# A change to a kernel

A Trainium2 kernel in raw Bass. Each change is traced through the code before it is run; then its result is given, and at the end why.

## The inputs

The reference program's inputs, by name, type and shape:

~~~text
x: float32 [8, 512, 512]
ctx_1024: float32 [8, 120, 512]
L0_xattn_Wk: float32 [512, 512]
L0_xattn_Wv: float32 [512, 512]
L0_xattn_bv: float32 [512]
L0_xattn_Wq: float32 [512, 512]
L0_xattn_bq: float32 [512]
L0_xattn_Wo: float32 [512, 512]
L0_xattn_bo: float32 [512]
L0_ffn_Wg: float32 [512, 8]
L0_ffn_bg: float32 [8]
L0_ffn_W1: float32 [8, 512, 512]
L0_ffn_b1: float32 [8, 512]
L0_ffn_W2: float32 [8, 512, 512]
L0_ffn_b2: float32 [8, 512]
~~~

## The kernel

This version passes the check below. Parts that the changes do not touch are left out, as marked.

~~~python
import concourse.bass as bass
from concourse import mybir
from contextlib import ExitStack
F32 = mybir.dt.float32
F16 = mybir.dt.float16
I32 = mybir.dt.int32
ALU = mybir.AluOpType
ACT = mybir.ActivationFunctionType
AX = mybir.AxisListType
P = 128
D = 512
C = D // P
B = 8
S = 512
K = 120
E = 8
T = B * S
# ... lines 18 to 20 left out
NT = T // P
# ... lines 22 to 27 left out
NJ = (T + E * (P - 1)) // P
R = 8
LAG = 3
NE = 8
NEARLY_GROUPS = 4
NJL = NJ - NE
FIRST = NE + 3
NJTURN = (NJ - FIRST) // R
HI_ROW, LO_ROW = 64, 96
# ... lines 37 to 61 left out
def need(eng, sem, value):
    if not (isinstance(value, int) and value <= 0):
        eng.wait_ge(sem, value)
def wait_apart(eng, sem, value, waits):
    if isinstance(value, int):
        return need(eng, sem, value)
    eng.wait_ge(sem, value)
    eng.sem_inc(waits, 1)
class Count:
    def __init__(self, sem, base=0):
        self.sem, self.base, self.n = sem, base, 0
# ... lines 73 to 76 left out
    def value(self):
        return self.base + self.n
class Slot:
    def __init__(self, base, turn=0):
        self.base, self.i = base, turn
    def __add__(self, n):
        return Slot(self.base + n, self.i)
    def __sub__(self, n):
        return Slot(self.base - n, self.i)
    @property
    def j(self):
        return self.i * R + self.base
    @property
    def buf(self):
        return self.base % R
    @property
    def turn(self):
        return self.i + self.base // R
    @property
    def half(self):
        return self.base % 2
    @property
    def pair(self):
        return self.i * (R // 2) + self.base // 2
    @property
    def real(self):
        return not isinstance(self.j, int) or 0 <= self.j < NJ
def early(t):
    return isinstance(t.j, int) and t.j < NE
def is_tile(t):
    return not isinstance(t, int) or 0 <= t < NT
def build(nc, x, ctx_in, Wk, Wv, bv, Wq, bq, Wo, bo, Wg, bg, W1, b1, W2, b2, out):
# ... lines 109 to 111 left out
    hidden = nc.dram_tensor("hidden_blocks", (2 * C * P, P), F32, kind="Internal").ap()
    ctx = ExitStack()
    with ctx:
# ... lines 115 to 136 left out
        before = sb("strictly_before", [P, P], F16)
# ... lines 138 to 143 left out
        half = sb("minus_half", [P, NT])
# ... lines 145 to 185 left out
        jota = sb("tile_numbers", [P, NJ])
        eota = sb("expert_numbers", [P, E])
        table = sb("tile_table", [P, 4, NJ], I32)
        early_ex = sb("early_tile_experts", [P, NE], I32)
        early_q = sb("early_tiles_by_expert", [P, E])
        gelu_warm = sb("gelu_table_warmed", [P, 1])
        early_v = sb("early_table_scratch", [P, NE * E + 2 * NE])
# ... lines 193 to 230 left out
        ge_e = early_v[:, 0:NE * E].rearrange("p (j e) -> p j e", j=NE)
        tv_e = early_v[:, NE * E:NE * (E + 2)].rearrange("p (v j) -> p v j", v=2)
        def xn2_in_of(t):
            return xn2_early[t.half] if isinstance(t.j, int) and t.j < C else xn2_in[t.half]
        def hid_of(t):
            return hid_early if t.half and isinstance(t.j, int) and t.j < EARLY_HIDDEN else hid[t.half]
        def hid_turned_of(t):
            return hid_turned_early if t.half and isinstance(t.j, int) and t.j < EARLY_HIDDEN else hid_turned[t.half]
        def hid_in_of(t):
            return hid_in_early if t.half and isinstance(t.j, int) and t.j < EARLY_HIDDEN else hid_in[t.half]
# ... lines 241 to 311 left out
        hc_done = sem("hidden_copied")
        hw_in = [sem(f"hidden_written_{n}") for n in range(2)]
        hl_in = [sem(f"hidden_by_column_blocks_loaded_{n}") for n in range(2)]
# ... lines 315 to 357 left out
        def each_step(eng, step, first, end, head=None):
            for n in range(first, FIRST):
                step(Slot(n))
            with eng.Fori(0, NJTURN) as i:
                if head is not None:
                    head(i)
                for q in range(R):
                    step(Slot(FIRST + q, i))
            for n in range(FIRST + R * NJTURN, end):
                step(Slot(n))
        block = ctx.enter_context(nc.Block())
        @block.sync
        def _(sp):
            def chunked(w):
                return w.rearrange("(c p) n -> p c n", p=P)
            def load_expert(e, loaded):
                for m, w in enumerate((W1, W2)):
# ... lines 375 to 379 left out
            def load_group(n):
                g = n % NM
                need(sp, stats1, M * (n - NM + 1))
# ... lines 383 to 402 left out
            def load_x(t, u):
                need(sp, x1_done, 2 * t - 2 * U + 2)
# ... lines 405 to 428 left out
                load_last_expert(u)
            load_last_x(U - 1)
            for u in range(C, U):
                load_last_expert(u)
            sp.wait_ge(early_tabled, 4)
            def first_rows(j, n):
                return nc.values_load_multi_w_load_instructions(
                    table[0:1, 0, bass.ds(j, n)], engines=[mybir.EngineType.SP], min_val=0, max_val=DUMMY,
                    skip_runtime_bounds_check_because="the table holds rows of the spans or the dummy rows")[1]
            def load_rows(t, start):
                if early(t):
                    sp.wait_ge(x1_done, 2 * (NT - U + t.j) + 2)
                wait_apart(sp, out_sent[t.buf], 16 * t.turn, sp_waits)
                sp.dma_start(rrow[t.buf], routed[bass.ds(start, P), :]).then_inc(row_in[t.buf], 16)
            starts = dict(enumerate(first_rows(0, NE)))
            for u in range(U):
                sp.wait_ge(sent[u], 16 * ((NEARLY_GROUPS + 1 - u // G) // 2))
            sp.wait_ge(pad_out, 16 * (E + 1))
            def load_blocks(t, start):
                if isinstance(t.j, int) and t.j < 2:
                    sp.wait_ge(pv_done, G * ((b2_at + 2 * D - 1) // (2 * D) + 1))
                if isinstance(t.j, int) and t.j == C:
                    sp.wait_ge(tx_done, NT)
                if not (isinstance(t.j, int) and C <= t.j < C + 2):
                    wait_apart(sp, x2t_done, t.j - 1, sp_waits)
                loaded = xn2_first[t.j] if isinstance(t.j, int) and t.j < C else xn2_at[t.half]
                for q in range(C):
                    sp.dma_start(xn2_in_of(t)[32 * q:32 * (q + 1), :].rearrange("j (a w) -> j a w", a=C),
                                 routed[bass.ds(start, P), P * q:P * (q + 1)].rearrange("(a j) w -> j a w", a=C))\
                        .then_inc(loaded, 16)
            for n in range(2):
                load_blocks(Slot(n), starts[n])
                load_rows(Slot(n), starts[n])
            def write_hidden(t):
                wait_apart(sp, hc_done, t.j + 1, sp_waits)
                sp.dma_start(hidden[P * C * t.half:P * C * (t.half + 1), :].rearrange("(q p) w -> p q w", q=C),
                             hid_of(t).rearrange("p (q w) -> p q w", q=C)).then_inc(hw_in[t.half], 16)
            def load_hidden(t):
                if isinstance(t.j, int) and t.j == 1:
                    sp.wait_ge(pv_done, G * ((b2_at + 4 * D - 1) // (2 * D) + 1))
                wait_apart(sp, hw_in[t.half], 16 * t.pair + 16, sp_waits)
                wait_apart(sp, ht_done, t.j - 1, sp_waits)
                sp.dma_start(hid_in_of(t), hidden[P * C * t.half:P * C * (t.half + 1), :]
                             .rearrange("(r a) w -> r (a w)", a=C)).then_inc(hl_in[t.half], 16)
            def late_ready():
                sp.wait_ge(tabled, 4)
# ... lines 475 to 487 stand in the diff
                    load_blocks(t + 4, starts[(t + 4).base])
                if isinstance(t.j, int) and t.j == -1:
# ... lines 490 to 498 stand in the diff
            each_step(sp, step, -2, NJ, turn_rows)
        @block.gpsimd
        def _(pool):
            seq = Count(pool_seq)
            def link(ins):
                seq.inc(ins)
                pool.wait_ge(pool_seq, seq.value)
            nc.gpsimd.memset(ones_f[:, :], 1.0).then_inc(consts, 1)
            nc.gpsimd.memset(ones_h[:, :], 1.0).then_inc(consts, 1)
            nc.gpsimd.memset(half[:, :], -0.5).then_inc(consts, 1)
            nc.gpsimd.memset(key_bias, 0.0).then_inc(consts, 1)
            nc.gpsimd.memset(bias_rows, 0.0).then_inc(consts, 1)
            nc.gpsimd.iota(seen[:, 0, :], pattern=[[SPAN // P, E]], base=1, channel_multiplier=0,
                           allow_small_or_imprecise_dtypes=True).then_inc(consts, 1)
            link(nc.gpsimd.memset(ident[:, :], 0.0))
            nc.gpsimd.affine_select(out=ident[:, :], in_=ident[:, :], compare_op=ALU.not_equal, fill=1.0, base=0,
                                    pattern=[[-1, P]], channel_multiplier=1).then_inc(consts, 1)
            link(nc.gpsimd.memset(before[:, :], 1.0))
            nc.gpsimd.affine_select(out=before[:, :], in_=before[:, :], compare_op=ALU.is_gt, fill=0.0, base=0,
                                    pattern=[[1, P]], channel_multiplier=-1).then_inc(consts, 1)
            nc.gpsimd.memset(b_split[:, :], 0.0).then_inc(consts, 1)
            link(nc.gpsimd.memset(expert_hot[:, :], 0.0))
            link(nc.gpsimd.affine_select(out=expert_hot[:, :], in_=expert_hot[:, :], compare_op=ALU.not_equal, fill=1.0,
                                         base=-HI_ROW, pattern=[[-1, E]], channel_multiplier=1))
            nc.gpsimd.affine_select(out=expert_hot[:, :], in_=expert_hot[:, :], compare_op=ALU.not_equal, fill=1.0,
                                    base=-LO_ROW, pattern=[[-1, E]], channel_multiplier=1).then_inc(consts, 1)
            nc.gpsimd.iota(base_row[:, :], pattern=[[SPAN, E]], base=P, channel_multiplier=0,
                           allow_small_or_imprecise_dtypes=True).then_inc(consts, 1)
            nc.gpsimd.iota(first_pick[:, :], pattern=[[-1, E]], base=E, channel_multiplier=0,
                           allow_small_or_imprecise_dtypes=True).then_inc(consts, 1)
            nc.gpsimd.iota(jota[:, :], pattern=[[1, NJ]], base=0, channel_multiplier=0,
                           allow_small_or_imprecise_dtypes=True).then_inc(consts, 1)
            nc.gpsimd.iota(tile_p[:, :], pattern=[[0, 1]], base=0, channel_multiplier=1,
                           allow_small_or_imprecise_dtypes=True).then_inc(consts, 1)
            nc.gpsimd.iota(negj_p[:, :], pattern=[[0, 1]], base=-P - DUMMY, channel_multiplier=-P,
# ... lines 534 to 536 left out
            nc.gpsimd.affine_select(out=upto[:, :, :], in_=upto[:, :, :], compare_op=ALU.is_ge, fill=0.0, base=0,
# ... lines 538 to 540 left out
            nc.gpsimd.iota(eota[:, :], pattern=[[1, E]], base=0, channel_multiplier=0,
# ... lines 542 to 565 left out
            link(nc.gpsimd.tensor_tensor(rstd1[:, :], ve1[:, :], half[:, :], ALU.pow))
            link(nc.gpsimd.tensor_scalar(negm1[:, :], mv1[:, :, 0], -1.0, 0.0, ALU.mult, ALU.add))
            nc.gpsimd.tensor_scalar(za[:, :].rearrange("p (t e) -> p t e", t=NT)[:, :, E], negm1[:, :], 1.0, 0.0, ALU.mult,
                                    ALU.add).then_inc(scal1, 1)
            nc.gpsimd.tensor_tensor(nmr1[:, :], negm1[:, :], rstd1[:, :], ALU.mult).then_inc(scal1, 1)
            nc.gpsimd.tensor_tensor(std1[:, :], ve1[:, :], rstd1[:, :], ALU.mult).then_inc(scal1, 1)
            pool.wait_ge(pre_dve, copies("dve", J_GSUM))
            for c in range(C):
                nc.gpsimd.tensor_scalar(kvb[:, :, 0, P * c + K:P * (c + 1)],
                                        wg_mid[:, c:c + 1, 0:E].to_broadcast([P, B, E]), 1.0, 0.0, ALU.mult, ALU.add)\
                    .then_inc(gates_in, 1)
            pool.wait_ge(w_early[NEARLY - 2], 32)
            for e in range(E + 1):
                pool.dma_start(routed[SPAN * e:SPAN * e + P, :], pad_row).then_inc(pad_out, 16)
            pool.wait_ge(pre_act, copies("act", J_KB + 1))
            nc.gpsimd.tensor_scalar(bias_rows[0:1, :], key_bias[0:1, :], 1.0, 0.0, ALU.mult, ALU.add).then_inc(bias_parts, 1)
            for n in POOL_UNITS[NW:]:
                split(n)
            pool.wait_ge(pre_mm, NJOBS)
            pool.wait_ge(pre_dve, copies("dve"))
            link(nc.gpsimd.iota(ids, pattern=[[P, U]], base=0, channel_multiplier=1))
            def scale(c, n, g):
                gs = slice(G * g, G * (g + 1))
                wait_apart(pool, stats2, G * n + G, pool_waits)
                c.inc(nc.gpsimd.tensor_scalar(ve2[:, gs], sum_sq[:, gs], 1.0 / D, EPS, ALU.mult, ALU.add))
                wait_apart(pool, pool_seq, c.value, pool_waits)
                c.inc(nc.gpsimd.tensor_tensor(rows[:, gs, D + 1], ve2[:, gs], half[:, 0:G], ALU.pow))
                wait_apart(pool, pool_seq, c.value, pool_waits)
                c.inc(nc.gpsimd.tensor_scalar(rows[:, gs, D], z[:, gs, E], -1.0, 0.0, ALU.mult, ALU.add))
                c.inc(nc.gpsimd.tensor_scalar(negm2[:, gs], z[:, gs, E], 1.0, 0.0, ALU.mult, ALU.add))
                c.inc(nc.gpsimd.tensor_tensor(zs[:, :, :], z[:, gs, 0:E],
                                              rows[:, gs, D + 1].unsqueeze(2).to_broadcast([P, G, E]), ALU.mult))
                wait_apart(pool, pool_seq, c.value, pool_waits)
                nc.gpsimd.tensor_tensor(zl[:, :, :], zs[:, :, :], bg_bc[:, :].unsqueeze(1).to_broadcast([P, G, E]),
# ... lines 600 to 605 stand in the diff
                                                  rows[:, j, D + 1:D + 2], ALU.add, ALU.mult))
                wait_apart(pool, pool_seq, c.value, pool_waits)
            def route(n, g):
                wait_apart(pool, slotted, n + 1, pool_waits)
                for j in range(G * g, G * (g + 1)):
                    pool.indirect_dma_start(routed, bass.IndirectOffsetOnAxis(ap=slot_i[:, j:j + 1], axis=0),
                                            rows[:, j, :], None).then_inc(sent[j], 16)
            def renumber(c, i, g):
                gs = slice(G * g, G * (g + 1))
                for j in range(G * g, G * (g + 1)):
                    wait_apart(pool, sent[j], i * 16 + 16, pool_waits)
                c.inc(nc.gpsimd.tensor_scalar(ids[:, gs], ids[:, gs], float(P * U), 1.0, ALU.add, ALU.mult))
                wait_apart(pool, pool_seq, c.value, pool_waits)
            pool.wait_ge(ld["bg"], 16)
            pool.wait_ge(consts, NCONST)
            pool.wait_ge(b_in, 32)
            for row in (HI_ROW, LO_ROW):
                nc.gpsimd.tensor_scalar(b_split[row:row + E, :], b_stage[row:row + E, :], WSCALE, 1.0, ALU.mult, ALU.mult)\
                    .then_inc(b_high, 1)
            pool.wait_ge(b_high, 2)
            def residual(t):
                wait_apart(pool, row_in[t.buf], 16 * t.turn + 16, pool_waits)
                row = rrow[t.buf]
                x1_again = nc.gpsimd.tensor_scalar(row[:, 0:D], row[:, 0:D], row[:, D + 3:D + 4], row[:, D:D + 1],
                                                   ALU.mult, ALU.add)
                if early(t):
                    x1_again.then_inc(res_ready, 1)
                    return
                x1_again.then_inc(res_half, 1)
                ex = pool.value_load(table[0:1, 2, bass.ds(t.j, 1)], min_val=0, max_val=(E - 1) * D)
                wait_apart(pool, res_half, t.j + 1 - NE, pool_waits)
                nc.gpsimd.tensor_tensor(row[:, 0:D], row[:, 0:D], kv[:, bass.ds(ex + b2_at, D)],
                                        ALU.add).then_inc(res_ready, 1)
            def send(t):
                wait_apart(pool, out_done, t.j + 1, pool_waits)
                ids_of = bass.IndirectOffsetOnAxis(ap=rrow[t.buf][:, D + 2:D + 3].bitcast(I32), axis=0)
                pool.indirect_dma_start(out_rows, ids_of, rrow[t.buf][:, 0:D], None, bounds_check=T - 1,
                                        oob_is_err=False).then_inc(out_sent[t.buf], 16)
            def step(t):
                if t.real:
                    if isinstance(t.j, int) and t.j == NE:
                        pool.wait_ge(bc_done, E)
                    residual(t)
                if (t - 4).real:
                    if t.base == FIRST + 1:
                        for r in range(R):
                            pool.wait_ge(out_sent[r], 16)
                    send(t - 4)
            for g in range(2 * NTURN):
                scale(seq, g, g % 2)
# ... lines 656 to 663 stand in the diff
        @block.scalar
        def _(act):
            chunk_rows = "(c p) -> c p"
            act.dma_start(brow12[0:C, :], bq.rearrange(chunk_rows, p=P)).then_inc(ld["bias"], 16)
            act.dma_start(brow12[C:2 * C, :], bv.rearrange(chunk_rows, p=P)).then_inc(ld["bias"], 16)
            act.dma_start(brow12[2 * C:3 * C, :], bo.rearrange(chunk_rows, p=P)).then_inc(ld["bias"], 16)
            act.dma_start(wg_sb[:, :, :], Wg.rearrange("(c p) e -> p c e", p=P)).then_inc(ld["wg"], 16)
            def copy(n, dst, src, scale=1.0):
                assert jobs[n] in ("act", "both")
                act.wait_ge(pre_mm, n + 1)
                nc.scalar.activation(dst, src, ACT.Copy, scale=scale).then_inc(pre_act, 1)
            def high(n):
                if n >= GAP:
                    split_by(act, n - GAP)
                nc.scalar.activation(w_split[:, bass.ds(n * 2 * D, D)], wall[:, bass.ds((n + GAP) * D, D)],
                                     ACT.Copy, scale=WSCALE).then_inc(high_done, 1)
            for c in range(C):
                act.wait_ge(wkq_in[c], 32)
                for part, w in ((wk_split, wk_sb), (wq_split, wq_sb)):
                    nc.scalar.activation(part[:, 0, c, :], w[:, c, :], ACT.Copy, scale=WSCALE).then_inc(wkq_high, 1)
            for k in range(C):
                n = J_KQ + k
                copy(n, kq[:, 0, k, :], bank[n % 8][:, :], 1.0 / WSCALE)
            for b in range(B):
                n = J_CTX + b
                w = min(P, B * K - P * b)
                copy(n, ctxT[:, 0, :, P * b:P * b + w], bank[n % 8][:, 0:C * w].rearrange("p (c s) -> p c s", c=C))
            for k in range(C):
                n = J_WOT + k
                copy(n, woT[:, 0, k, :], bank[n % 8][:, :], WSCALE)
            act.dma_start(bo_bc, bo.partition_broadcast(P)).then_inc(ld["bo"], 16)
            act.dma_start(bg_bc[:, :], bg.partition_broadcast(P)).then_inc(ld["bg"], 16)
# ... lines 696 to 726 left out
            def normalise(t, j, turn):
                last = isinstance(t, int) and t >= NT - U
                act.wait_ge(x_last_in[j] if last else x_in[j], 16 if last else turn * 16 + 16)
                need(act, tx_done, t - 1)
# ... lines 731 to 733 left out
            def xT(t, j):
                act.wait_ge(tx_done, t + 1)
                need(act, s_done, t - 1)
                nc.scalar.activation(xnT[j % 2], bank[0][:, :].rearrange("p (c t) -> p c t", c=C),
                                     ACT.Copy).then_inc(xT_done, 1)
            def exp(t, j):
                act.wait_ge(s_read, 2 * t + 2)
                need(act, pt_done, t - 1)
                nc.scalar.activation(prob[j % 2], bank[2 + j % 2][:, 0:K], ACT.Exp, bias=negmax[:, j:j + 1],
                                     accum_out=rowsum[:, j:j + 1]).then_inc(exp_done, 1)
            def spread(t, j):
                act.wait_ge(x1_done, 2 * t + 2)
                need(act, stats2, t)
                nc.scalar.activation(squares[:, :], rows[:, j, 0:D], ACT.Square, bias=z[:, j, E:EM],
                                     accum_out=sum_sq[:, j:j + 1]).then_inc(stats2, 1)
            def step(k, j, turn):
# ... lines 750 to 760 left out
            step(-2, U - 2, -1)
            act.wait_ge(pre_mm, J_VG + 1)
            act.wait_ge(bias_parts, 2)
            step(-1, U - 1, -1)
            high_of(NEARLY - 1)
            act.wait_ge(pre_mm, NJOBS)
            for k in range(0, NT):
                step(k, k % U, k // U)
# ... lines 769 to 773 left out
                    high(n)
            def x2_high(t):
                act.wait_ge(x2t_done, t.j + 1)
                if isinstance(t.j, int) and t.j < 2:
                    act.wait_ge(low_done, shared(E * NW - 1 + t.j))
                need(act, h_done, t.j - 1)
                nc.scalar.activation(x2T[t.half][:, 0:C, :], xn2_turned.rearrange("p (c t) -> p c t", c=C),
                                     ACT.Copy).then_inc(x2h_done, 1)
            def copy_hidden(t):
                act.wait_ge(h_done, t.j + 1)
                if isinstance(t.j, int) and t.j == 1:
                    act.wait_ge(pv_done, G * ((b2_at + 5 * D - 1) // (2 * D) + 1))
                need(act, hw_in[t.half], 16 * t.pair)
                nc.scalar.activation(hid_of(t), bank[UP_BANK[t.half]][:, :], ACT.Copy, scale=1.0 / WSCALE).then_inc(hc_done, 1)
            def gelu(t):
                ex = act.value_load(table[0:1, 3, bass.ds(t.j, 1)], min_val=0, max_val=(E - 1) * C)
                act.wait_ge(ht_done, t.j + 1)
                for c in range(C):
                    nc.scalar.activation(hid_turned_of(t)[:, P * c:P * (c + 1)],
                                         hid_turned_of(t)[:, P * c:P * (c + 1)], ACT.Gelu,
                                         bias=b1_cols[:, :, :].rearrange("p e c -> p (e c)")[:, bass.ds(ex + c, 1)])\
                        .then_inc(g_done, 1)
            def g_high(t):
                act.wait_ge(g_done, C * t.j + C)
                need(act, y_done, t.j - 1)
                nc.scalar.activation(gelT[t.half][:, 0:C, :], hid_turned_of(t).rearrange("p (c t) -> p c t", c=C),
                                     ACT.Copy).then_inc(gh_done, 1)
            def copy_bias(n):
                act.wait_ge(bc_mm, n + 1)
                e = SPREAD_ORDER[n]
                nc.scalar.activation(kv[:, b2_at + D * e:b2_at + D * (e + 1)], bank[SPREAD_BANK[n % 3]][:, :], ACT.Copy,
                                     scale=1.0 / WSCALE).then_inc(bc_done, 1)
            def step_of(t):
# ... lines 807 to 813 stand in the diff
                    if t.j == 5:
                        act.wait_ge(x2t_done, C)
                    if t.j == NE:
                        act.wait_ge(gl_done, EARLY_HIDDEN)
                    for n in range(SPREADS[t.j][0]):
                        copy_bias(first + n)
                if (t - 2).real:
                    gelu(t - 2)
                    g_high(t - 2)
                if (t + 2).real:
                    x2_high(t + 2)
                if isinstance(t.j, int) and t.j in SPREADS:
                    for n in range(SPREADS[t.j][0], sum(SPREADS[t.j])):
                        copy_bias(first + n)
            x2_high(Slot(0))
            step(NT, 0, NTURN)
            nc.scalar.activation(gelu_warm[:, :], half[:, 0:1], ACT.Gelu)
            x2_high(Slot(1))
            step(NT + 1, 1, NTURN)
            copy_hidden(Slot(0))
            x2_high(Slot(2))
            step(NT + 2, 2, NTURN)
            copy_hidden(Slot(1))
            step(NT + 3, 3, NTURN)
            x2_high(Slot(3))
            copy_hidden(Slot(2))
# ... lines 840 to 847 stand in the diff
            seq = Count(dve_seq)
            def link(ins):
                seq.inc(ins)
                dve.wait_ge(dve_seq, seq.value)
            def ready(n):
                assert jobs[n] == "dve"
                dve.wait_ge(pre_mm, n + 1)
            def low_part(n, a, src, scale=1.0):
                assert jobs[n] == "both"
                dve.wait_ge(pre_act, copies("act", n))
                nc.vector.scalar_tensor_tensor(a[1], src, scale, a[0], ALU.mult, ALU.subtract).then_inc(pre_dve, 1)
            def moments_of_x(n):
                dve.wait_ge(xg_in[n % NM], 16 * (n // NM + 1))
                for u in range(M):
                    seq.inc(nc.vector.bn_stats(stats[:, u, :], xm[:, M * (n % NM) + u, :]))
                dve.wait_ge(dve_seq, seq.value)
                for u in range(M):
                    nc.vector.bn_aggr(mv1[:, M * n + u, :], stats[:, u, :]).then_inc(stats1, 1)
                dve.wait_ge(stats1, M * (n + 1))
            for c in range(C):
                for m, (part, w) in enumerate(((wk_split, wk_sb), (wq_split, wq_sb))):
                    dve.wait_ge(wkq_high, 2 * c + m + 1)
                    nc.vector.scalar_tensor_tensor(part[:, 1, c, :], w[:, c, :], WSCALE, part[:, 0, c, :], ALU.mult,
                                                   ALU.subtract).then_inc(wkq_low, 1)
            for k in range(C):
                n = J_KQ + k
                low_part(n, [kq[:, h, k, :] for h in range(2)], bank[n % 8][:, :], 1.0 / WSCALE)
            n = J_BIAS
            ready(n)
            nc.vector.tensor_copy(bcol[:, :], bank[n % 8][:, 0:3 * C]).then_inc(pre_dve, 1)
            dve.wait_ge(pre_dve, copies("dve", J_BIAS))
            n = J_GSUM
            ready(n)
# ... lines 881 to 978 left out
            def pT(t, j):
                dve.wait_ge(pt_done, t + 1)
                need(dve, pv_done, t - 1)
                nc.vector.tensor_copy(probT[j % 2], bank[4 + j % 2][0:K, 0:P]).then_inc(pT_done, 1)
            def mixed(c, t, j, turn):
# ... lines 984 to 989 left out
                need(dve, sent[j], 16 * turn)
                x_of = xs2[j] if isinstance(t, int) and t >= NT - U else xs[:, j, :]
                nc.vector.scalar_tensor_tensor(rows[:, j, 0:D], bank[6 + j % 2][:, :], rinv[:, j:j + 1],
                                               x_of, ALU.mult, ALU.add).then_inc(x1_done, 1)
            def step(c, k, j, turn, picks=True):
# ... lines 995 to 1004 left out
            def x2_turn(t):
                if isinstance(t.j, int) and t.j < C:
                    dve.wait_ge(xn2_first[t.j], 16 * C)
                else:
                    dve.wait_ge(xn2_at[t.half], 16 * C * (t.pair - C // 2) + 16 * C)
                need(dve, x2h_done, t.j)
                need(dve, x2l_done, t.j)
                nc.vector.transpose(xn2_turned.rearrange("p (c a j) -> p a c j", c=C, a=C),
                                    xn2_in_of(t).rearrange("p (a i c) -> p a c i", a=C, c=C)).then_inc(x2t_done, 1)
            def x2_low(t):
                dve.wait_ge(x2h_done, t.j + 1)
                nc.vector.tensor_tensor(x2T[t.half][:, C:2 * C, :], xn2_turned.rearrange("p (c t) -> p c t", c=C),
                                        x2T[t.half][:, 0:C, :], ALU.subtract).then_inc(x2l_done, 1)
            c = seq
            def summed(a):
                for s, sh in enumerate((1, 2, 4)):
                    link(nc.vector.tensor_tensor(a[:, s + 1, 4:], a[:, s, 4:], a[:, s, 4 - sh:4 - sh + E], ALU.add))
            def early_counts():
# ... lines 1023 to 1029 left out
                link(nc.vector.tensor_single_scalar(early_q[:, :], vrow[:, :], float(NE), ALU.min))
                link(nc.vector.scalar_tensor_tensor(early_q[:, :], cum[:, 3, 4:], float(NE), early_q[:, :], ALU.min,
                                                    ALU.subtract))
                link(nc.vector.scalar_tensor_tensor(vrow[:, :], vrow[:, :], -float(P), base_row[:, :], ALU.mult, ALU.add))
            def early_table():
                shape = [P, NE, E]
                link(nc.vector.tensor_tensor(ge_e[:, :, :], jota[:, 0:NE].unsqueeze(2).to_broadcast(shape),
                                             cum[:, 3:4, 4:].to_broadcast(shape), ALU.is_ge))
                link(nc.vector.tensor_reduce(tv_e[:, 0, :], ge_e[:, :, :], AX.X, ALU.add))
            def early_spans():
                shape = [P, NE, E]
# ... lines 1041 to 1045 left out
                nc.vector.scalar_tensor_tensor(table[:, 0, 0:NE], jota[:, 0:NE], float(P), tv_e[:, 1, :], ALU.mult,
                                               ALU.add).then_inc(early_tabled, 1)
                nc.vector.tensor_scalar(table[:, 1, 0:NE], tv_e[:, 0, :], float(E - 1), float(NW * 2 * D), ALU.min,
# ... lines 1049 to 1051 left out
                nc.vector.tensor_scalar(table[:, 3, 0:NE], tv_e[:, 0, :], float(E - 1), float(C), ALU.min,
                                        ALU.mult).then_inc(early_tabled, 1)
            for k in range(NT):
                step(c, k, k % U, k // U)
                if k == NT - 2:
                    x2_turn(Slot(0))
                if k == NT - 1:
                    x2_low(Slot(0))
# ... lines 1060 to 1072 left out
                if k == G * NEARLY_GROUPS + 11:
                    early_spans()
            def h_turn(t):
                dve.wait_ge(hl_in[t.half], 16 * t.pair + 16)
                if isinstance(t.j, int) and t.j == EARLY_HIDDEN + 1:
                    for u in range(U):
                        dve.wait_ge(sent[u], 16 * NTURN)
                need(dve, gl_done, t.j - 1)
                nc.vector.transpose(hid_turned_of(t).rearrange("p (c j a) -> p a c j", c=C, a=C),
                                    hid_in_of(t).rearrange("p (a i c) -> p a c i", a=C, c=C)).then_inc(ht_done, 1)
            def g_low(t):
                dve.wait_ge(gh_done, t.j + 1)
                nc.vector.tensor_tensor(gelT[t.half][:, C:2 * C, :], hid_turned_of(t).rearrange("p (c t) -> p c t", c=C),
                                        gelT[t.half][:, 0:C, :], ALU.subtract).then_inc(gl_done, 1)
            def finish(t):
                dve.wait_ge(y_done, t.j + 1)
                dve.wait_ge(res_ready, t.j + 1)
                nc.vector.scalar_tensor_tensor(rrow[t.buf][:, 0:D], bank[DOWN_BANK[t.half]][:, :], 1.0 / WSCALE,
                                               rrow[t.buf][:, 0:D], ALU.mult, ALU.add).then_inc(out_done, 1)
            step(c, NT, 0, NTURN, picks=False)
            low(E * NW - 1)
            x2_turn(Slot(1))
            pT(NT - 1, U - 1)
            pick_experts(c, 2 * NTURN - 2, 0)
            x2_low(Slot(1))
            place(c, 2 * NTURN - 2, 0)
            x2_turn(Slot(2))
            mixed(c, NT - 2, U - 2, NTURN - 1)
            x2_low(Slot(2))
            mixed(c, NT - 1, U - 1, NTURN - 1)
            x2_turn(Slot(3))
            x2_low(Slot(3))
            x2_turn(Slot(4))
# ... lines 1106 to 1120 stand in the diff
            link(nc.vector.tensor_single_scalar(ti[:, :], ti[:, :], P.bit_length() - 1, ALU.arith_shift_right))
# ... lines 1122 to 1134 stand in the diff
            link(nc.vector.scalar_tensor_tensor(late_ge[0:Q, :], eota[0:Q, :], late_col[:, 0, 0:1], vrow[0:Q, :],
                                                ALU.is_equal, ALU.mult))
            link(nc.vector.tensor_reduce(late_v[0:Q, 1:2], late_ge[0:Q, :], AX.X, ALU.add))
            link(nc.vector.scalar_tensor_tensor(late_col[:, 1, 0:1], late_v[0:Q, 0:1], float(DUMMY), late_v[0:Q, 1:2], ALU.add,
                                                ALU.add))
            link(nc.vector.transpose(late_row[:, :, :].rearrange("p v j -> p (v j)"),
                                     late_col[:, :, :].rearrange("p v j -> p (v j)")))
            nc.vector.tensor_scalar(table[0:1, 0, NE:NJ], late_row[0:1, 1, 0:NJL], 1.0, None, ALU.mult).then_inc(tabled, 1)
            for n, width in ((1, NW * 2 * D), (2, D), (3, C)):
# ... lines 1144 to 1161 stand in the diff
            PARTS = ((0, 0), (0, 1), (1, 0))
            def free(n):
                if n >= 8:
                    copied(pe, n - 8)
            pe.wait_ge(consts, 2)
            for _ in range(NWARM):
                mm(bank[7][:, 0:P], ones_h[:, :], ones_h[:, :], start=True, stop=True)
            for e in range(C):
                pe.wait_ge(wkq_high, 2 * e + 2)
                for u, v in ((0, 0), (1, 0), (0, 1)):
                    if u + v:
                        pe.wait_ge(wkq_low, 2 * e + 1 + v)
                    for k in range(C):
                        last = mm(bank[(J_KQ + k) % 8][:, :], wk_split[:, u, e, P * k:P * (k + 1)], wq_split[:, v, e, :],
                                  start=(e == 0 and u + v == 0), stop=(e == C - 1 and v == 1))
                        if e == C - 1 and v == 1:
                            last.then_inc(pre_mm, 1)
            pe.wait_ge(consts, NCONST)
            pe.wait_ge(ld["bias"], 48)
            n = J_BIAS
            nc.tensor.transpose(bank[n % 8][:, 0:3 * C], brow12[:, :], ident[0:3 * C, 0:3 * C]).then_inc(pre_mm, 1)
            pe.wait_ge(ld["wg"], 16)
            n = J_GSUM
            for e in range(C):
                last = mm(bank[n % 8][:, 0:E], ones_f[:, :], wg_sb[:, e, :], start=(e == 0), stop=(e == C - 1))
            last.then_inc(pre_mm, 1)
            for b in range(B):
                n = J_CTX + b
                free(n)
                if b in (0, 4, 7):
                    pe.wait_ge(ctx_in_at[(0, 4, 7).index(b)], 16)
                w = min(P, B * K - P * b)
# ... lines 1194 to 1302 left out
            def transpose_x(t, j):
                pe.wait_ge(xn_ready, t + 1)
                need(pe, xT_done, t)
# ... lines 1306 to 1316 left out
            def transpose_p(t, j):
                pe.wait_ge(exp_done, t + 1)
                need(pe, x1_done, 2 * t - 3)
                nc.tensor.transpose(bank[4 + j % 2][0:K, 0:P], prob[j % 2], ident[:, :]).then_inc(pt_done, 1)
            def mix(t, j, b):
                pe.wait_ge(pT_done, t + 1)
                need(pe, x1_done, 2 * t - 2)
# ... lines 1324 to 1335 left out
            def step(k, j, turn):
# ... lines 1337 to 1346 left out
            for k in range(NT - 2):
                step(k, k % U, k // U)
# ... lines 1349 to 1364 left out
            def up(t, ex):
                need(pe, hc_done, t.j - 1)
                pe.wait_ge(x2l_done, t.j + 1)
                product(bank[UP_BANK[t.half]][:, :], x2T[t.half], ex).then_inc(h_done, 1)
            def down(t, ex, hot=None):
                need(pe, out_done, t.j - 1)
                if early(t):
                    spread_row(bank[DOWN_BANK[t.half]][:, :], hot)
                pe.wait_ge(gl_done, t.j + 1)
                product(bank[DOWN_BANK[t.half]][:, :], gelT[t.half], ex + C * 2 * D, early(t)).then_inc(y_done, 1)
            def spread_bias(n):
                need(pe, bc_done, n - 2)
# ... lines 1377 to 1402 left out
            step(NT - 2, U - 2, NTURN - 1)
# ... lines 1404 to 1406 left out
            step(NT - 1, U - 1, NTURN - 1)
            ex_e += experts(2, 2)
            step(NT, 0, NTURN)
# ... lines 1410 to 1412 left out
            step(NT + 1, 1, NTURN)
            step(NT + 2, 2, NTURN)
# ... lines 1415 to 1432 left out
            for n in range(C + 1, NE):
# ... lines 1434 to 1440 left out
            late = experts(NE, FIRST - NE)
            for n in range(NE, FIRST):
                up(Slot(n), late[n - NE])
                for _ in range(SPREADS.get(n, (0, 0))[0]):
                    spread_bias(next(spreads))
                if n - LAG < NE:
                    down_early(n - LAG)
                else:
                    down(Slot(n - LAG), late[n - LAG - NE])
# ... lines 1450 to 1452 left out
            for n in range(FIRST, FIRST + R * NJTURN, R // 2):
                carried = steps(Slot(n - LAG), R // 2, carried)
            tail = FIRST + R * NJTURN
            ex = carried + experts(tail, NJ - tail)
            ups, downs = list(range(tail, NJ)), list(range(tail - LAG, NJ))
# ... lines 1458 to 1481 left out
~~~

## The check

Each version is built for the chip and then run in the instruction-level simulator with its race detector on. The run must end, and the outputs must be finite and agree with the reference within bounds. A version can fail by a data race, a semaphore race, a deadlock, NaN or inf, wrong values, a read of memory that it has not written, or a refusal by the build. The simulator fills memory that was never written with NaN and refuses most reads of bytes that still belong to an earlier tile.

## Change 1, to the kernel above

~~~diff
--- before.py
+++ after.py
@@ -475,13 +475,17 @@
                 for u in range(U):
                     sp.wait_ge(sent[u], 16 * NTURN)
             def step(t):
-                if t.real:
+                if t.real and not (isinstance(t.j, int) and 0 < t.j <= C):
                     write_hidden(t)
+                if isinstance(t.j, int) and t.j == C - 1:
+                    write_hidden(t + 1)
+                    load_hidden(t)
                 if isinstance(t.j, int) and t.j == NE - 3:
+                    late_ready()
+                    starts.update(enumerate(first_rows(NE, 1), NE))
+                    load_blocks(t + 3, starts[(t + 3).base])
                     load_hidden(t)
-                    late_ready()
-                    starts.update(enumerate(first_rows(NE, FIRST + 4 - NE), NE))
-                    load_blocks(t + 3, starts[(t + 3).base])
+                    starts.update(enumerate(first_rows(NE + 1, FIRST + 3 - NE), NE + 1))
                 if isinstance(t.j, int) and t.j == FIRST + R * NJTURN:
                     starts.update(enumerate(first_rows(t.j + 3, NJ - t.j - 3), t.j + 3))
                 if (t + 4).real and not (isinstance(t.j, int) and t.j in (0, 1, NE - 4)):
@@ -490,9 +494,12 @@
                     load_blocks(Slot(C), starts[C])
                 if (t + 3).real and not (isinstance(t.j, int) and t.j < -1):
                     load_rows(t + 3, starts[(t + 3).base])
-                if t.real and not (isinstance(t.j, int) and t.j == NE - 3):
+                if isinstance(t.j, int) and t.j in (1, C - 2):
+                    write_hidden(t + 1)
+                if t.real and not (isinstance(t.j, int) and t.j in (C - 1, NE - 3)):
                     load_hidden(t)
                 if isinstance(t.j, int) and t.j == 0:
+                    write_hidden(Slot(1))
                     load_blocks(Slot(C + 1), starts[C + 1])
             def turn_rows(i):
                 starts.update(enumerate(first_rows((Slot(FIRST + 3, i)).j, R + 1), FIRST + 3))
@@ -600,6 +607,8 @@
                                         ALU.add).then_inc(scal2, 1)
                 c.inc(nc.gpsimd.tensor_tensor(rows[:, gs, D + 3], ve2[:, gs], rows[:, gs, D + 1], ALU.mult))
                 if n == 2 * NTURN - 1:
+                    residual(Slot(0))
+                    residual(Slot(1))
                     pool.wait_ge(picked, n + 1)
                 for j in range(G * g, G * (g + 1)):
                     c.inc(nc.gpsimd.tensor_scalar(rows[:, j, 0:D], rows[:, j, 0:D], negm2[:, j:j + 1],
@@ -656,8 +665,7 @@
                 if g >= 2:
                     renumber(seq, g // 2 - 1, g % 2)
                 route(g, g % 2)
-            for n in range(3):
-                residual(Slot(n))
+            residual(Slot(2))
             each_step(pool, step, 3, NJ + 4)
             for r in range(R):
                 pool.wait_ge(out_sent[r], 16 * len(range(r, NJ, R)))
@@ -807,7 +815,7 @@
                 if isinstance(t.j, int) and t.j == EARLY_HIDDEN + 1:
                     for u in range(U):
                         act.wait_ge(sent[u], 16 * NTURN)
-                if t.real:
+                if t.real and not (isinstance(t.j, int) and t.j <= C):
                     copy_hidden(t)
                 if isinstance(t.j, int) and t.j in SPREADS:
                     first = sum(sum(SPREADS[k]) for k in SPREADS if k < t.j)
@@ -840,8 +848,10 @@
             x2_high(Slot(4))
             act.wait_ge(b1_in, 16)
             act.wait_ge(early_tabled, 4)
+            copy_hidden(Slot(3))
             gelu(Slot(0))
             g_high(Slot(0))
+            copy_hidden(Slot(4))
             each_step(act, step_of, 3, NJ + 2)
         @block.vector
         def _(dve):
@@ -1106,15 +1116,19 @@
             x2_low(Slot(4))
             h_turn(Slot(0))
             pick_experts(c, 2 * NTURN - 1, 1)
+            h_turn(Slot(1))
             g_low(Slot(0))
-            h_turn(Slot(1))
             place(c, 2 * NTURN - 1, 1)
             nc.vector.engine_nop().then_inc(pairs_counted, 1)
             x2_turn(Slot(5))
             g_low(Slot(1))
             h_turn(Slot(2))
+            finish(Slot(0))
             x2_low(Slot(5))
             x2_turn(Slot(6))
+            g_low(Slot(2))
+            h_turn(Slot(3))
+            finish(Slot(1))
             dve.wait_ge(counted, 1)
             end_row = ends
             link(nc.vector.scalar_tensor_tensor(ti[:, :], end_row, float(P - 1), base_row[:, :], ALU.add, ALU.subtract))
@@ -1122,13 +1136,11 @@
             link(nc.vector.tensor_tensor(cum[:, 0, 4:], ti[:, :], early_q[:, :], ALU.subtract))
             link(nc.vector.tensor_tensor(cum_of[:, :, :], cum[:, 0:1, 4:].to_broadcast([P, E, E]), upto[:, :, :], ALU.mult))
             link(nc.vector.tensor_reduce(cum[:, 3, 4:], cum_of[:, :, :], AX.X, ALU.add))
-            g_low(Slot(2))
-            finish(Slot(0))
             x2_low(Slot(6))
+            g_low(Slot(3))
             seq.inc(nc.vector.tensor_scalar(late_ge[:, :], cum[:, 3, 4:], tile_p[:, 0:1], None, ALU.is_le))
             link(nc.vector.tensor_tensor(vrow[:, :], cum[:, 3, 4:], cum[:, 0, 4:], ALU.subtract))
             seq.inc(nc.vector.tensor_reduce(late_col[:, 0, 0:1], late_ge[0:Q, :], AX.X, ALU.add))
-            h_turn(Slot(3))
             link(nc.vector.scalar_tensor_tensor(vrow[:, :], vrow[:, :], float(P), end_row, ALU.mult, ALU.add))
             seq.inc(nc.vector.tensor_scalar(late_v[0:Q, 0:1], late_col[:, 0, 0:1], float(E), negj_p[0:Q, 0:1], ALU.is_lt,
                                             ALU.mult))
@@ -1144,18 +1156,22 @@
                 nc.vector.tensor_scalar(table[0:1, n, NE:NJ], late_row[0:1, 0, 0:NJL], float(E - 1), float(width), ALU.min,
                                         ALU.mult).then_inc(tabled, 1)
             x2_turn(Slot(7))
+            h_turn(Slot(4))
+            x2_low(Slot(7))
             def step(t):
                 if (t - 4).real:
                     finish(t - 4)
                 if (t - 2).real:
                     g_low(t - 2)
+                if isinstance(t.j, int) and t.j == NE - 2:
+                    x2_turn(t + 2)
                 if (t - 1).real:
                     h_turn(t - 1)
                 if (t + 2).real:
                     x2_low(t + 2)
                 if (t + 3).real:
                     x2_turn(t + 3)
-            each_step(dve, step, 5, NJ + 4)
+            each_step(dve, step, NE - 2, NJ + 4)
         @block.tensor
         def _(pe):
             mm = nc.tensor.matmul
~~~

### Trace

1. The diff in order.
- SP step: `write_hidden` for tiles 1 to 4 moves earlier. `load_hidden(3)` moves into step 3. At step 5, `late_ready` and `load_blocks(8)` precede `load_hidden(5)`, and the table read is split 1 + 6.
- Pool: `residual` of slots 0 and 1 moves into the last `scale`.
- ACT: `copy_hidden` of 3 and 4 leaves the loop and surrounds `gelu(0)`, `g_high(0)`.
- DVE: `h_turn` 1, 3 and 4, `g_low` 2 and 3, `finish` 0 and 1, and `x2_low(7)` move. `x2_turn(8)` gets its own line, and the loop starts at 6.
- Semaphores touched include hc_done, hw_in, hl_in, ht_done, gh_done, gl_done, res_ready, out_done, x2t_done, x2l_done.

2. Constants: T = 4096, NT = 32, NJ = 5112 // 128 = 39, FIRST = 11, NJTURN = 3, tail from 35, C = 4.

3. Is every tile handled once on SP?
- Step 0: write 0, rows 3, load 0, write 1, blocks 5.
- Step 1: rows 4, write 2, load 1.
- Step 2: blocks 6, rows 5, write 3, load 2.
- Step 3: write 4, load 3, blocks 7, rows 6.
- Step 4: rows 7, load 4.
- Step 5: write 5, late_ready, blocks 8, load 5, blocks 9, rows 8.
- Step 6 onward is as before. The writes and loads each run 0, 1, 2, ... without a gap.
- `starts` gets key 8 and then 9 to 13 (FIRST + 3 − NE = 6, starting NE + 1 and counting 6, so 9 to 14). The old read was 8 to 14, since FIRST + 4 − NE = 7. The same keys are covered.

4. DVE counts.
- Before the loop: h_turn 0,1,2,3,4; g_low 0,1,2,3; finish 0,1; x2_low and x2_turn through 7.
- Step 6: finish 2, g_low 4, x2_turn 8, h_turn 5, x2_low 8, x2_turn 9.
- Step 7: finish 3, g_low 5, h_turn 6, x2_low 9, x2_turn 10.
- The semaphore counts therefore still name the tiles. The loop end is unchanged.

5. ACT counts. copy_hidden 0, 1, 2 are the old lines, then 3, 4. `t.j <= C` skips 3 and 4, and step 5 copies 5. Can copy 3 wait for something behind it? It waits `h_done` 4 and `hw_in[1]` 16. `up(3)` needs hc_done 2 and x2l_done 4, both early. The lag of 3 puts `down(0)` behind `up(3)` in the printed loops' pattern, but the PE lines for slots 3 and 4 are left out. Copy 4 may sit behind `down(0)`, which needs `g_low(0)`. The g_high(0) that it needs is already issued before copy 4.

6. Does `h_turn(1)` before `g_low(0)` close a cycle? It needs load 1, which SP issues after write 2. Write 2 needs `hc_done` 3, from copy 2, which precedes gelu(0). No cycle. h_turn(1) and tile 0 use different halves, so `hid_turned` is not shared.

7. `h_turn(2)` needs load 2 behind write 3, so hc_done 4, which is copy 3, before gelu(0). It also needs gl_done 1, from the `g_low(0)` above it. `finish(0)` needs y_done 1 and res_ready 1. Pool gives the latter in `scale` before `pool.wait_ge(picked, n + 1)`.

8. Can Pool stall there? `residual(0)` waits `row_in[0]` 16. SP's row load for it needs x1_done 2*(NT−U)+2, earlier routing groups and pv_done. At this point `scale(7)` has waited `stats2` for its whole group, so every `mixed` for those tiles is done. Row 1 comes in the same SP prologue, before any hidden write. `row_in` gives the data; res_ready remains in slot order 0, 1, 2.

9. `g_low(2)` needs gh_done 3, from ACT step 4: gelu(2) waits ht_done 3 (h_turn(2) is above), g_high(2) waits y_done 1. ACT step 3 first runs x2_high(5), needing x2_turn(5), which is above. `h_turn(3)` needs load 3, behind write 4: hc_done 5 comes from copy 4. `finish(1)` needs y_done 2, from gl_done 2, above. Nothing there waits on `counted`, unless an unseen PE line does.

10. `g_low(3)` needs gh_done 4 from ACT step 5. Copy 5 needs up(5), so x2l_done 6: `x2_low(5)` is far above. g_high(3) needs y_done 2. SP meanwhile waits `tabled` 4 after write 5. Do DVE lines before the table need a later SP DMA? h_turn(3) needs load 3, x2_turn(6) needs blocks 6, both issued earlier. After the table, x2_turn(7) uses blocks 7 (step 3), and h_turn(4) uses load 4 (step 4). x2_low(7) needs x2_high(7) in ACT step 5, behind gelu(3), whose ht_done 4 exists.

11. Step 6: g_low(4) needs ht_done 5, done. x2_turn(8) needs blocks 8, whose wait is x2t_done 7. h_turn(5) needs load 5, whose waits are ht_done 4 and hw_in[1] 48. Blocks 9 needs x2t_done 8, given by x2_turn(7). This orders without a cycle. At the tail only the old body runs.

12. Two increments in flight on one semaphore? Write 2 follows copy 2, which waited hw_in[0] 16. Write 3 follows copy 3, which waited hw_in[1] 16. Write 4 follows copy 4, at hw_in[0] 32. Load 2 waits ht_done 1, load 3 waits 2, so hl_in is likewise apart.

13. On-chip reuse. Copy 4 overwrites `hid[0]` after write 2 landed. h_turn(4) overwrites hid_turned[0] after gl_done 3. Load 3 rewrites the odd hid_in after ht_done 2. The sent wait at EARLY_HIDDEN + 1 on ACT would be bypassed if that slot were 3 or 4; the constant's line is left out, so this gives no finding.

14. DRAM reuse. Write 2 overwrites `hidden` half 0, which load 0 reads. Formerly load 1's wait for write 1 stood between them, so a later DMA on the queue had completed. Now the order is load 0, write 1, rows 4, write 2, then the wait. No semaphore shows load 0 finished: hc_done 3 goes back to x2_low(2), before h_turn(0). The same holds for load 1 against write 3 and load 2 against write 4.

15. How serious is that? Under the Trainium skill's DMA page, within one queue of one SDMA engine the completion of a later descriptor shows that an earlier one has finished reading, yet nothing orders the 16 engines among themselves. On that reading the new distance is weaker, since row splits of write and load differ. In the old steady state, write t against load t−2 also had no compute semaphore: x2_low(t) follows only h_turn(t−3). It rested on the SP queue's order, either directly or through write t−1's completion. A detector that keeps one queue's earlier reads before its later writes accepts both versions; one that counts only completions rejects the new one. Printed lines do not decide between them.

16. DVE table chain: `late_col` is written by an incremented instruction, and the next `link` waits the full count before its reader, so removing h_turn(3) between them loses no wait. The moved g_low and finish touch none of cum, vrow or ti.

17. Weighing: counts, slots and waits agree in each loop, and no cycle is seen. The riskiest access is write 2 over load 0 in `hidden`, held only by the shared SP queue with its in-order reads. A pass is forecast, with a data race there as the main alternative.

Verdict before the run: it passes the check (chance of passing: 62 in 100).

### Result

The version failed with a data race.

~~~text
RaceCondition: Single-core race (core 0)
WRITE(hidden_blocks) without proper synchronization with prior op READ(hidden_blocks) that updates hidden_by_column_blocks_loaded_0 to 16, but this WRITE only waited on hidden_by_column_blocks_loaded_0 >= 0. Both are SDMA packets (numbered per (queue, engine) ring, over the whole run, in the order their producers registered them): prior is packets on HWDGE queue of SP (qSPDynamicHW) engines 0,1,2,3,4,5,6,7,8,9,10,11,12,13,14,15 (#110 on engine 0); current is packets on HWDGE queue of SP (qSPDynamicHW) engines 0,1,2,3,4,5,6,7,8,9,10,11,12,13,14,15 (#117 on engine 0): the two DMAs spray these by [cut]
Prior Instruction I-417 :  SP DMACopy wait:S[hidden_written_0]>=16 out=[dt.float32@work_set+5152:[[6176, 128], [1, 512]]] in=[dt.float32@hidden_blocks_set:[[512, 128], [1, 512]]] queue=qSPDynamicHW mode=Copy oob_is_err=True cce_op=AluOpType.bypass single_packet=False ant_dge_precooked=True  update:S[hidden_by_column_blocks_loaded_0]+=16
Current Instruction I-443 :  SP DMACopy wait:S[hidden_copied]>=3 out=[dt.float32@hidden_blocks_set:[[128, 128], [16384, 4], [1, 128]]] in=[dt.float32@work_set+4640:[[6176, 128], [128, 4], [1, 128]]] queue=qSPDynamicHW mode=Copy oob_is_err=True cce_op=AluOpType.bypass single_packet=False ant_dge_precooked=True  update:S[hidden_written_0]+=16
~~~

## Trying a fix

Step 14 found it: I-443 is write 2 (hidden_copied >= 3), I-417 is load 0. Writes 2, 3 and 4 lack proof that loads 0, 1 and 2 finished. Write 5 repeats the slip: load 4 waits for write 4, issued before load 3. Each needs its half's previous load complete.

~~~diff
--- before.py
+++ after.py
@@ -461,4 +461,6 @@
                 load_rows(Slot(n), starts[n])
             def write_hidden(t):
+                if isinstance(t.j, int) and t.j <= C + 1:
+                    need(sp, hl_in[t.half], 16 * t.pair)
                 wait_apart(sp, hc_done, t.j + 1, sp_waits)
                 sp.dma_start(hidden[P * C * t.half:P * C * (t.half + 1), :].rearrange("(q p) w -> p q w", q=C),
~~~

Writes 2 to 5 now wait for counts 16, 16, 32 and 32 of the half's load semaphore, which loads 0 to 3 supply. Each load is issued before the write that waits for it, so no cycle arises. From write 6 on, the wait for write t-1 again covers load t-2. The remaining risk is a second fault in the moved table, expert or early-buffer work, where some lines are left out. Chance of passing: 77 in 100.

The patched version passed the check.

The pass confirms that the four waits are enough for this check and reveals no second fault; it was not run on a chip. The patch cures the hazard and keeps the earlier writes. It gives up the overlap of each of writes 2 to 5 with the previous load of its half. "Each needs its half's previous load complete" is too strong: a completion queued behind that load on all 16 engines would also do. No count was tested alone.

## Why change 1 failed

The Trainium skill's DMA page gives the rule: nothing orders DMAs across the 16 engines. Before the change, load 1 waited for write 1, queued behind load 0, before write 2 was issued; that completion on all 16 engines showed load 0's reads finished. The change issues write 2 ahead of load 1 and its wait. A chip could read tile 2's values for tile 0 (likely, not run).

The trace in hindsight. Step 14 reached the pair and the lost wait. Step 15 then left it undecided, and step 17 forecast a pass over it. Step 15 described the old steady state as resting on queue order "either directly or through write t−1's completion". The code gives only the second, and for writes 2 to 5 the new order drops it.

Step 15 even cited that the 16 engines are unordered and that the row splits differ, then said "Printed lines do not decide between them". The two access patterns in `write_hidden` and `load_hidden` decide it. Step 17 leaned on "in-order reads" of a shared queue, which cover only one engine at a time.

Step 14 also missed load 3 against write 5, a pair that the patched version guards. Its order leaves out blocks 5, which step 3 lists between write 1 and rows 4; no wait for load 0 comes with it. Step 3 wrote keys "9 to 13" before the correct 9 to 14. Step 1 says that `load_hidden(3)` moves into step 3; it stood at the end of that step before and only moves ahead of blocks 7 and rows 6.

To carry over. When a DMA write to a reused DRAM half is issued earlier, find the awaited completion that shows the previous read of that half finished on every engine. A shared issuing queue does not replace it when read and write split the rows differently.
